# A change to a kernel

A Trainium2 kernel in Tile. Each change is traced through the code before it is run; then its result is given, and at the end why.

## The inputs

From the reference program:

~~~python
kernel_name = 'mk_adj_preln_d2_adj_512_d2737d'
def setup_inputs(seed: int = 0):
    np.random.seed(seed)
    _w = jnp.asarray
    def _rec_inputs():
        import jax
        import jax.numpy as jnp
        _gk = jax.random.key(seed)
        x = 7.22e-05 + 1 * jax.random.normal(jax.random.fold_in(_gk, 1), (64, 256, 512), jnp.float32)
        _a = jax.random.bernoulli(jax.random.fold_in(_gk, 2), 0.03125, (256, 256))
        _af = _a.astype(jnp.float32)
        adj = _af
        return x, adj
    x, adj = _rec_inputs()
    def _L0_gnn_setup():
        import jax, jax.numpy as jnp
        import numpy as np
        B, N, D = (8, 2048, 512)
        key = jax.random.key(seed)
        k1, k2, k3, k4, k5 = jax.random.split(key, 5)
        neuron_states = jax.random.normal(k1, (B, N, D), dtype=jnp.float32)
        adjacency = jax.random.randint(k2, (N, N), 0, 2).astype(jnp.float32)
        scale = 1.0 / np.sqrt(D)
        Wq = jax.random.normal(k3, (D, D), dtype=jnp.float32) * scale
        Wk = jax.random.normal(k4, (D, D), dtype=jnp.float32) * scale
        Wv = jax.random.normal(k5, (D, D), dtype=jnp.float32) * scale
        return {'neuron_states': neuron_states, 'adjacency': adjacency, 'Wq': Wq, 'Wk': Wk, 'Wv': Wv}
    _L0_gnn_all = _L0_gnn_setup()
    _L0_gnn_in = {k: v for k, v in _L0_gnn_all.items() if k in ('Wq', 'Wk', 'Wv', )}
    del _L0_gnn_all
    def _L1_gnn_setup():
        import jax, jax.numpy as jnp
        import numpy as np
        B, N, D, O = (8, 4096, 512, 512)
        key = jax.random.key(seed)
        k1, k2, k3, k4 = jax.random.split(key, 4)
        x = jax.random.normal(k1, (B, N, D), dtype=jnp.float32)
        adj = jax.random.uniform(k2, (N, N), dtype=jnp.float32)
        weight = jax.random.normal(k3, (D, O), dtype=jnp.float32) * 0.02
        bias = jax.random.normal(k4, (O,), dtype=jnp.float32) * 0.02
        return {'x': x, 'adj': adj, 'weight': weight, 'bias': bias}
    _L1_gnn_all = _L1_gnn_setup()
    _L1_gnn_in = {k: v for k, v in _L1_gnn_all.items() if k in ('weight', 'bias', )}
    del _L1_gnn_all
    return {
        "x": x,
        "adj": adj,
        "L0_gnn_Wq": _L0_gnn_in["Wq"],
        "L0_gnn_Wk": _L0_gnn_in["Wk"],
        "L0_gnn_Wv": _L0_gnn_in["Wv"],
        "L1_gnn_weight": _L1_gnn_in["weight"],
        "L1_gnn_bias": _L1_gnn_in["bias"],
    }
~~~

## The kernel

This version passes the check below.

~~~python
from contextlib import ExitStack
import concourse.bass as bass
import concourse.tile as tile
from concourse import mybir
from concourse.bass import ts
from concourse.masks import make_identity
from concourse._compat import with_exitstack
F32 = mybir.dt.float32
F32R = mybir.dt.float32r
I32 = mybir.dt.int32
AF = mybir.ActivationFunctionType
ALU = mybir.AluOpType
EngineType = mybir.EngineType
EPS = 1e-5
@with_exitstack
def kernel_body(
    ctx: ExitStack,
    tc: tile.TileContext,
    x: bass.AP,
    adj: bass.AP,
    wq: bass.AP,
    wk: bass.AP,
    wv: bass.AP,
    weight: bass.AP,
    bias: bass.AP,
    out: bass.AP,
):
    nc = tc.nc
    P = 128
    B, N, D = x.shape
    DC = D // P
    NC = N // P
    NB = 2
    TC = NB * NC
    T = NB * N
    NP = B // NB
    HD = D // 2
    HT_ = T // 2
    HC = DC // 2
    S = 32
    xs = x.rearrange("(i b) (c p) d -> i p b c d", b=NB, p=P)
    outs = out.rearrange("(i b) (c p) d -> i p b c d", b=NB, p=P)
    const = ctx.enter_context(tc.tile_pool(name="const", bufs=1))
    twice = ctx.enter_context(tc.tile_pool(name="twice", bufs=2))
    work = ctx.enter_context(tc.tile_pool(name="work", bufs=1))
    small = ctx.enter_context(tc.tile_pool(name="small", bufs=3))
    ps_m = ctx.enter_context(tc.tile_pool(name="ps_m", bufs=8, space=bass.MemoryType.PSUM))
    X, H, HL, G, V, R, H2, Y, HL2, Y2, second_h = ({} for _ in range(11))
    ring = [const.tile([P, NB, NC, D], F32, name=f"x_ring{n}") for n in range(5)]
    blocks = const.tile([P, TC, DC, P], F32, name="blocks")
    v_room = const.tile([P, D], F32, name="v_room")
    def load(i, queue=nc.sync):
        X[i] = ring[i % len(ring)]
        queue.dma_start(out=X[i], in_=xs[i])
    wq_sb = work.tile([P, DC, D], F32, tag="g", name="wq_sb")
    wk_sb = twice.tile([P, DC, D], F32, tag="v", name="wk_sb")
    wv_sb = work.tile([P, DC, D], F32, tag="h2", name="wv_sb")
    adj_sb = work.tile([P, NC, N], F32, tag="placed", name="adj_sb")
    w_sb = const.tile([P, DC, D], F32, name="w_sb")
    bias_bc = const.tile([P, D], F32, name="bias_bc")
    nc.scalar.dma_start(out=adj_sb, in_=adj.rearrange("(c p) n -> p c n", p=P))
    for e in range(DC):
        nc.sync.dma_start(out=wq_sb[:, e], in_=wq[e * P : (e + 1) * P, :])
        nc.scalar.dma_start(out=wk_sb[:, e], in_=wk[e * P : (e + 1) * P, :])
    load(0)
    ones = const.tile([P, 1], F32, name="ones")
    nc.gpsimd.memset(ones, 1.0)
    warm = work.tile([P, P], F32, tag="turned", name="warm")
    nc.gpsimd.memset(warm, 0.0)
    ident = const.tile([P, P], F32, name="ident")
    make_identity(nc, ident)
    def load_wv():
        nc.scalar.dma_start(out=wv_sb, in_=wv.rearrange("(c p) d -> p c d", p=P))
    def load_w_and_bias():
        nc.scalar.dma_start(out=w_sb, in_=weight.rearrange("(c p) d -> p c d", p=P))
        nc.scalar.dma_start(
            out=bias_bc, in_=bass.AP(tensor=bias.tensor, offset=bias.offset, ap=[[0, P], [1, D]])
        )
    def flat(t):
        return t.rearrange("p b c d -> p (b c) d")
    def right_blocks(w):
        return lambda j, k: w[:, j * HC : (j + 1) * HC, k * HD : (k + 1) * HD]
    def right_operands(b, t):
        sub = nc.vector.tensor_sub
        diff = t[3] if len(t) > 3 else b(0, 1)
        steps = [
            lambda: sub(t[1], b(1, 1), b(0, 1)),
            lambda: sub(diff, b(0, 1), b(0, 0)),
            lambda: sub(t[0], b(1, 1), diff),
            lambda: sub(t[2], b(1, 0), t[0]),
        ]
        return {1: b(0, 0), 2: b(1, 0), 3: b(1, 1), 4: t[2], 5: diff, 6: t[0], 7: t[1]}, steps
    def weight_operands(w, name):
        t = const.tile([P, 3, HC, HD], F32, name=f"{name}_t")
        return right_operands(right_blocks(w), [t[:, n] for n in range(3)])
    def second_right(right, name):
        factors, steps = {}, []
        for n in (2, 3):
            t = const.tile([P, 3, P], F32, name=f"{name}_t{n}")
            factors[n], more = right_operands(
                lambda j, k, f=right[n]: f[:, j, ts(k, P)], [t[:, r] for r in range(3)]
            )
            steps += more
        return factors, steps
    def run(steps):
        for step in steps:
            step()
    def left_blocks(at):
        return lambda i, j: at[:, j * HC : (j + 1) * HC, i]
    def left_factors(a, s):
        v = nc.vector
        total = s[3] if len(s) > 3 else a(1, 0)
        steps = [
            lambda: v.tensor_sub(s[0], a(0, 0), a(1, 0)),
            lambda: v.tensor_add(total, a(1, 0), a(1, 1)),
            lambda: v.tensor_sub(s[1], total, a(0, 0)),
            lambda: v.tensor_sub(s[2], a(0, 1), s[1]),
        ]
        return {1: a(0, 0), 2: a(0, 1), 3: s[2], 4: a(1, 1), 5: total, 6: s[1], 7: s[0]}, steps
    def left_operands(pool, at, tag, i):
        s = pool.tile([P, 3, HC, HT_], F32, tag=tag, name=f"{tag}_{i}")
        return left_factors(left_blocks(at), [s[:, n] for n in range(3)])
    def winograd_steps(product, take, early=False):
        bank_a = ps_m.tile([P, 512], F32, tag="pm", name="bank_a")
        bank_c = ps_m.tile([P, 512], F32, tag="pm", name="bank_c")
        bank_b = ps_m.tile([P, 512], F32, tag="pm", name="bank_b")
        order = [
            (bank_a, 1, True, 0, 0, True),
            (bank_c, 5, True, 1, 1, True),
            (bank_a, 6, False, 0, 1, True),
            (bank_c, 3, False, 0, 1, False),
            (bank_a, 7, False, 1, 1, False),
            (bank_b, 2, True, 0, 0, False),
            (bank_a, 4, False, 1, 0, True),
        ]
        if early:
            order.insert(1, order.pop(5))
        def step(bank, n, start, i, k, first):
            product(bank, n, start)
            take(i, k, bank, first)
        return [(lambda args=args: step(*args)) for args in order]
    def two_levels(product, take, matmul, add):
        bank_a = ps_m.tile([P, 512], F32, tag="pm", name="bank_a")
        bank_c = ps_m.tile([P, 512], F32, tag="pm", name="bank_c")
        bank_d = ps_m.tile([P, 512], F32, tag="pm", name="bank_d")
        bank_e = ps_m.tile([P, 512], F32, tag="pm", name="bank_e")
        by_k = bank_d.rearrange("p (k s n) -> p k s n", k=2, s=2)
        at_b, at_c = by_k[:, :, 0], by_k[:, :, 1]
        at_a = bank_e[:, : 2 * P].rearrange("p (k n) -> p k n", k=2)
        def both(at, n, start=False):
            for k in range(2):
                matmul(at[:, k], k + 2, n, start and k == 0)
        def a1():
            product(bank_a, 1, True)
            take(0, 0, bank_a, True)
        def c5():
            product(bank_c, 5, True)
            take(1, 1, bank_c, True)
        def a6():
            product(bank_a, 6, False)
            take(0, 1, bank_a, True)
        def c():
            take(0, 1, bank_c, False)
        def a7():
            product(bank_a, 7, False)
            take(1, 1, bank_a, False)
        def a4():
            product(bank_a, 4, False)
            take(1, 0, bank_a, True)
        def g1():
            both(at_a, 1, True)
            both(at_c, 5, True)
            add(0, 0, at_a)
            add(1, 1, at_c)
        def g2():
            both(at_a, 6)
            both(at_c, 3)
            add(0, 1, at_a)
        def g3():
            both(at_a, 7)
            both(at_b, 2)
            add(1, 1, at_a)
            add(0, None, bank_d)
        def g4():
            both(at_a, 4)
            add(1, 0, at_a)
        return dict(a1=a1, c5=c5, a6=a6, c=c, a7=a7, a4=a4, g1=g1, g2=g2, g3=g3, g4=g4)
    def winograd(product, take, side={}, early=False):
        run_steps(winograd_steps(product, take, early), side)
    def run_steps(steps, side):
        for at, step in enumerate(steps):
            step()
            run(side.get(at, ()))
    def product_tokens_moving(left, right):
        def product(bank, n, start):
            for e in range(HC):
                for d in range(HC):
                    nc.tensor.matmul(
                        bank[:, e * HT_ : (e + 1) * HT_], right[n][:, d, ts(e, P)], left[n][:, d, :],
                        start=(start and e == 0 and d == 0), stop=(d == HC - 1),
                        skip_group_check=True,
                    )
        return product
    def product_weights_moving(left, right):
        def product(bank, n, start):
            for b in range(NB):
                for d in range(HC):
                    nc.tensor.matmul(
                        bank[:, b * HD : (b + 1) * HD], left[n][:, d, ts(b, P)], right[n][:, d, :],
                        start=(start and b == 0 and d == 0), stop=(d == HC - 1),
                        skip_group_check=True,
                    )
        return product
    def product_of_tokens(left, right):
        def product(bank, n, start):
            for b in range(NB):
                for d in range(HC):
                    nc.tensor.matmul(
                        bank[:, ts(b, P)], right[n][:, d, ts(b, P)], left[n][:, d, ts(b, P)],
                        start=(start and b == 0 and d == 0), stop=(d == HC - 1),
                        skip_group_check=True,
                    )
        return product
    def norm(src):
        st = small.tile([P, TC, 6], F32, tag="st", name="st")
        mv = small.tile([P, TC, 2], F32, tag="mv", name="mv")
        rs = small.tile([P, TC], F32, tag="rs", name="rs")
        nb = small.tile([P, TC], F32, tag="nb", name="nb")
        def chunk(c):
            nc.vector.bn_stats(st[:, c, :], src[:, c, :])
            nc.vector.bn_aggr(mv[:, c, :], st[:, c, :])
        def root():
            nc.vector.tensor_scalar(rs, mv[:, :, 1], 0.0, EPS, op0=ALU.max, op1=ALU.add)
            nc.scalar.activation(rs, rs, AF.Sqrt)
        def end():
            nc.vector.reciprocal(rs, rs)
            nc.vector.scalar_tensor_tensor(nb, mv[:, :, 0], -1.0, rs, op0=ALU.mult, op1=ALU.mult)
        def relu(dst, c):
            nc.scalar.activation(
                dst, src[:, c, :], AF.Relu, bias=nb[:, c : c + 1], scale=rs[:, c : c + 1]
            )
        return [(lambda c=c: chunk(c)) for c in range(TC)], root, end, relu
    def norm_by_scalar(src):
        sm = small.tile([P, TC], F32, tag="sm", name="sm")
        sq = small.tile([P, TC], F32, tag="sq", name="sq")
        rs = small.tile([P, TC], F32, tag="rs", name="rs")
        nb = small.tile([P, TC], F32, tag="nb", name="nb")
        scratch = blocks.rearrange("p c d e -> p (c d e)")[:, 3 * D :]
        def total(c):
            nc.scalar.activation(scratch, src[:, c, :], AF.Copy, accum_out=sm[:, c : c + 1])
        def mean():
            nc.vector.tensor_single_scalar(sm, sm, -1.0 / D, op=ALU.mult)
        def square(c):
            nc.scalar.activation(
                scratch, src[:, c, :], AF.Square, bias=sm[:, c : c + 1], accum_out=sq[:, c : c + 1]
            )
        def root():
            nc.vector.tensor_scalar(sq, sq, 0.0, EPS * D, op0=ALU.max, op1=ALU.add)
            nc.scalar.activation(rs, sq, AF.Sqrt, scale=1.0 / D)
        def end():
            nc.vector.reciprocal(rs, rs)
            nc.vector.tensor_tensor(nb, sm, rs, ALU.mult)
        def relu(dst, c):
            nc.scalar.activation(
                dst, src[:, c, :], AF.Relu, bias=nb[:, c : c + 1], scale=rs[:, c : c + 1]
            )
        def each(f):
            return [(lambda c=c: f(c)) for c in range(TC)]
        return each(total), mean, each(square), root, end, relu
    def ln0(i):
        if i == 0:
            H[i] = blocks.rearrange("p c d e -> p c (d e)")
        else:
            H[i] = work.tile([P, TC, D], F32, tag="hy", name=f"h_{i}")
        h = H[i]
        chunks, root, end, relu = norm(flat(X[i]))
        return chunks, root, end, [(lambda c=c: relu(h[:, c, :], c)) for c in range(TC)]
    def relus_of_h(i, relu):
        H[i] = h = work.tile([P, TC, D], F32, tag="hy", name=f"h_{i}")
        return [(lambda c=c: relu(h[:, c, :], c)) for c in range(TC)]
    def new_ht(i):
        hh = twice.tile([P, DC * NC + 3 * HC, HT_], F32, tag="ht", name=f"ht_{i}")
        ht = hh[:, : DC * NC].rearrange("p (d h) n -> p d h n", h=NC)
        pair = hh[:, DC * NC : DC * NC + 2 * HC].rearrange("p (d e) n -> p d e n", e=2)
        HL[i], sums = left_factors(left_blocks(ht), [hh[:, DC * NC + 2 * HC :], pair[:, :, 1], pair[:, :, 0]])
        def second():
            room = work.tile([P, 4, 2, P], F32, tag="hs2", name=f"hs2_{i}")
            two = hh[:, HC * NC : DC * NC + 2 * HC].rearrange("p (w d e) n -> p w d e n", w=2, e=2)
            factors, steps = left_factors(
                lambda b, d: two[:, :, d, 0, ts(b, P)], [room[:, n] for n in range(4)]
            )
            HL2[i] = {k: {n: f[:, k - 2] for n, f in factors.items()} for k in (2, 3)}
            return steps
        second_h[i] = second
        return ht, sums
    def transposes_by_matmul(i):
        h = H.pop(i)
        ht, sums = new_ht(i)
        for d in range(DC):
            pt = ps_m.tile([P, T], F32, tag="pm", name="pt")
            for half in range(NC):
                for b in range(NB):
                    nc.tensor.transpose(
                        pt[:, ts(half * NB + b, P)], h[:, b * NC + half, ts(d, P)], ident
                    )
            nc.scalar.copy(ht[:, d].rearrange("p h t -> p (h t)"), pt)
        return sums
    def place_blocks(i):
        h = H.pop(i)
        hv = h.rearrange("p c (d e) -> p c d e", e=P)
        for j in range(P // S):
            for k in range(P // S):
                nc.sync.dma_start(
                    out=blocks[ts(j, S), :, :, ts(k, S)], in_=hv[ts(k, S), :, :, ts(j, S)]
                )
    def transpose_blocks(i):
        ht, sums = new_ht(i)
        by_half = blocks.rearrange("p (b h) d n -> p b h d n", b=NB)
        def step(d, half):
            nc.vector.transpose(
                ht[:, d, half].rearrange("p (b n) -> p b n", b=NB), by_half[:, :, half, d]
            )
        return [(lambda d=d, k=k: step(d, k)) for d in range(DC) for k in range(NC)], sums
    def g_product(i):
        g = work.tile([P, DC, NC, HT_], F32, tag="g", name=f"g_{i}")
        G[i] = g
        def take(t, k, bank, first):
            dst = g[:, k * HC : (k + 1) * HC, t, :]
            src = bank.rearrange("p (e t) -> p e t", e=HC)
            if first:
                nc.scalar.copy(dst, src)
            else:
                nc.vector.tensor_add(dst, src, dst)
        return product_tokens_moving(HL[i], m_right), take
    def project_g(i, side={}):
        winograd(*g_product(i), side)
    def g_by_two_levels(i):
        product, take = g_product(i)
        g = G[i].rearrange("p (k e) t n -> p k e t n", k=2)
        def matmul(out, k, n, start):
            nc.tensor.matmul(
                out, m_second[k][n], HL2[i][k][n], start=start, stop=True, skip_group_check=True
            )
        def add(b, e, sums):
            if e is None:
                dst, sums = G_all[:, :, 0, ts(b, P)], sums.rearrange("p (c n) -> p c n", c=DC)
            else:
                dst = g[:, :, e, 0, ts(b, P)]
            nc.vector.tensor_add(dst, sums, dst)
        G_all = G[i]
        return two_levels(product, take, matmul, add)
    def spare_blocks():
        room = blocks.rearrange("p c d e -> p (c d e)")
        return [room[:, ts(n, 512)].rearrange("p (a b) -> p a b", a=2) for n in range(3)]
    def g_operands(i, room=None):
        g = G[i]
        if room is None:
            t = work.tile([P, 3, HC, HT_], F32, tag="ys", name=f"gt_{i}")
            room = [t[:, n] for n in range(3)]
        G[i], steps = right_operands(lambda j, k: g[:, j * HC : (j + 1) * HC, k], room)
        return steps
    def v_products(i):
        V[i] = twice.tile([P, NB, NC, D], F32, tag="v", name=f"v_{i}")
        def take(t, k, bank, first):
            dst = V[i][:, :, t, k * HD : (k + 1) * HD]
            src = bank.rearrange("p (b e) -> p b e", b=NB)
            if first:
                nc.scalar.copy(dst, src)
            else:
                nc.vector.tensor_add(dst, src, dst)
        return product_weights_moving(HL[i], wv_right), take
    def project_v(i, side={}):
        winograd(*v_products(i), side)
    def second_weights_moving(left, right, x):
        def matmul(out, k, n, start):
            nc.tensor.matmul(
                out, left[k][n], right[k][n], start=start, stop=True, skip_group_check=True
            )
        def add(b, e, sums):
            if e is None:
                dst = x[:, b, 0, :]
            else:
                dst = x[:, b, 0, :].rearrange("p (k e n) -> p k e n", k=2, e=2)[:, :, e]
            nc.vector.tensor_add(dst, sums, dst)
        return matmul, add
    def v_by_two_levels(i):
        products = v_products(i)
        return two_levels(*products, *second_weights_moving(HL2[i], wv_second, V[i]))
    def scores(i, side={}, by_matmul=False, inside=False):
        left, right = HL.pop(i), G.pop(i)
        rel = work.tile([P, NB, NC, N], F32, tag="rel", name=f"rel_{i}")
        placed = work.tile([P, NB, NC, NC, P], F32, tag="placed", name=f"placed_{i}")
        turned = work.tile([P, NB, NC, NC, P], F32, tag="turned", name=f"turned_{i}")
        rn = small.tile([P, NB, NC], F32, tag="rn", name="rn")
        R[i] = turned, rel, placed
        def take(t, k, bank, first):
            dst = rel[:, :, k, ts(t, P)]
            src = bank[:, :HT_].rearrange("p (b m) -> p b m", b=NB)
            if first:
                nc.scalar.copy(dst, src)
            else:
                nc.vector.tensor_add(dst, src, dst)
        def mask(k):
            nc.vector.tensor_mul(
                rel[:, :, k], rel[:, :, k], adjt_sb[:, k : k + 1, :].to_broadcast([P, NB, N])
            )
        def square_sum(b, k):
            nc.scalar.activation(
                placed[:, b, k].rearrange("p t n -> p (t n)"), rel[:, b, k], AF.Square,
                accum_out=rn[:, b, k : k + 1],
            )
        def root():
            nc.scalar.activation(rn, rn, AF.Sqrt)
        def inverse():
            nc.vector.reciprocal(rn, rn)
        def scale(b, k):
            nc.scalar.activation(rel[:, b, k], rel[:, b, k], AF.Copy, scale=rn[:, b, k : k + 1])
        def place():
            rv = rel.rearrange("p b k (t m) -> p (b k t) m", m=P)
            pv = placed.rearrange("p b k t n -> p (b k t) n")
            for j in range(P // S):
                for k in range(P // S):
                    nc.sync.dma_start(out=pv[ts(j, S), :, ts(k, S)], in_=rv[ts(k, S), :, ts(j, S)])
        def turn(b, k):
            nc.vector.transpose(turned[:, b, :, k], placed[:, b, k])
        def each(f):
            return [(lambda b=b, k=k: f(b, k)) for k in range(NC) for b in range(NB)]
        def turn_at_once():
            for b in range(NB):
                pt = ps_m.tile([P, T], F32, tag="pm", name="pr")
                for t in range(NC):
                    for k in range(NC):
                        nc.tensor.transpose(
                            pt[:, ts(t * NC + k, P)], rel[:, b, k, ts(t, P)], ident
                        )
                nc.scalar.copy(turned[:, b].rearrange("p t k n -> p (t k n)"), pt)
        masks, squares = [lambda: mask(0), lambda: mask(1)], each(square_sum)
        if inside:
            side = by_slot(side, {5: masks[1:], 6: squares[2:]})
            masks, squares = masks[:1], squares[:2]
        winograd(product_of_tokens(left, right), take, side)
        if by_matmul:
            return masks, squares, root, inverse, rn, turn_at_once
        return (
            masks, squares, root, inverse, each(scale), place,
            each(turn),
        )
    def attend(i, side={}, scale=None):
        rel, v, xt = R.pop(i)[0], flat(V.pop(i)), flat(X[i])
        for b in range(NB):
            for n in range(NC):
                c = b * NC + n
                pm = ps_m.tile([P, 512], F32, tag="pm", name="pu")
                for m in range(NC):
                    nc.tensor.matmul(
                        pm[:, :D], rel[:, b, m, n], v[:, b * NC + m, :],
                        start=(m == 0), stop=(m == NC - 1),
                    )
                if scale is None:
                    nc.vector.tensor_add(xt[:, c, :], pm[:, :D], xt[:, c, :])
                else:
                    nc.vector.scalar_tensor_tensor(
                        xt[:, c, :], pm[:, :D], scale[:, b, n : n + 1], xt[:, c, :],
                        op0=ALU.mult, op1=ALU.add,
                    )
                run(side.get(c, ()))
    def attend_operands(i):
        turned, rel, placed = R.pop(i)
        v, spare = V.pop(i), placed.rearrange("p b k t n -> p (b k t n)")
        t = [
            r.rearrange("p (b n) -> p b n", b=NB) for r in (spare[:, :D], v_room, spare[:, D:])
        ]
        room = rel.rearrange("p b k m -> p (b k m)")
        left, left_steps = left_factors(
            lambda n, m: turned[:, :, m, n],
            [room[:, ts(j, HT_)].rearrange("p (b n) -> p b n", b=NB) for j in range(3)],
        )
        right, right_steps = right_operands(
            lambda m, k: v[:, :, m, ts(k, HD)], t
        )
        R[i] = left, right
        return right_steps, left_steps
    def attend_steps(i):
        xt, (left, right) = X[i], R.pop(i)
        def product(bank, n, start):
            for b in range(NB):
                nc.tensor.matmul(
                    bank[:, ts(b, HD)], left[n][:, b], right[n][:, b],
                    start=(start and b == 0), stop=True, skip_group_check=True,
                )
        def take(t, k, bank, first):
            dst = xt[:, :, t, ts(k, HD)]
            nc.vector.tensor_add(dst, bank.rearrange("p (b e) -> p b e", b=NB), dst)
        return winograd_steps(product, take)
    def attend_and_v(i, mixed, v, side):
        one, five, six, three, seven, two, four = attend_steps(i)
        run_steps([
            lambda: run([one, mixed["g4"]]),
            lambda: run([five, v["g1"]]),
            lambda: run([six, v["a7"]]),
            lambda: run([three, v["g2"]]),
            lambda: run([two, v["a4"]]),
            lambda: run([seven, v["g3"]]),
            lambda: run([four, v["g4"]]),
        ], side)
    def ln1(i, exact):
        xt = flat(X[i])
        chunks, root, end, relu = norm(xt)
        H2[i] = work.tile([P, 2, TC, D], F32R if exact else F32, tag="h2", name=f"h2_{i}")
        dst, whole_h = H2[i], {}
        if not exact:
            H2[i] = dst[:, 0]
        def relu_of(c):
            if exact:
                if not whole_h:
                    room = work.tile([P, 2, D], F32, tag="turned", name="h2c")
                    whole_h.update((n, room[:, n % 2]) for n in range(TC))
            relu(whole_h[c] if exact else dst[:, 0, c, :], c)
        def upper(c):
            if exact:
                nc.scalar.copy(dst[:, 0, c, :], whole_h[c])
        def lower(c):
            if exact:
                nc.vector.tensor_sub(dst[:, 1, c, :], whole_h[c], dst[:, 0, c, :].bitcast(F32))
        def each(f):
            return [(lambda c=c: f(c)) for c in range(TC)]
        return chunks, root, end, each(relu_of), each(upper), each(lower)
    def add_bias(i):
        xt = flat(X[i])
        add = nc.gpsimd.tensor_tensor
        return [
            (lambda c=c: add(xt[:, c, :], xt[:, c, :], bias_bc, ALU.add)) for c in range(TC)
        ]
    def gather_steps(i, exact):
        h2 = H2.pop(i)
        if exact:
            terms = [(h2[:, s], adjt_r[:, m, :], m) for m in range(NC) for s in range(2)]
        else:
            terms = [(h2, adjt_sb[:, m, :], m) for m in range(NC)]
        y = work.tile([P, DC, NC, NB, P], F32, tag="hy", name=f"yt_{i}")
        def step(b, d0):
            pm = ps_m.tile([P, 2, N], F32, tag="pm", name="py")
            for d in range(2):
                for n, (left, right, m) in enumerate(terms):
                    nc.tensor.matmul(
                        pm[:, d, :], left[:, b * NC + m, ts(d0 + d, P)], right,
                        start=(n == 0), stop=(n == len(terms) - 1),
                    )
            nc.scalar.copy(
                y[:, d0 : d0 + 2, :, b, :], pm.rearrange("p d (h n) -> p d h n", h=NC)
            )
        Y[i], sums = left_operands(work, y.rearrange("p d h b n -> p d h (b n)"), "ys", i)
        return [(lambda b=b, d0=d0: step(b, d0)) for d0 in range(0, DC, 2) for b in range(NB)], sums
    def gather(i, exact, side={}):
        steps, sums = gather_steps(i, exact)
        run_steps(steps, side)
        return sums
    def second_of_y(i, pool_tag="h2"):
        room = work.tile([P, 2, 3, P], F32, tag=pool_tag, name=f"ys2_{i}")
        factors, steps = {}, []
        for k in (2, 3):
            factors[k], more = left_factors(
                lambda b, d, f=Y[i][k]: f[:, d, ts(b, P)], [room[:, k - 2, n] for n in range(3)]
            )
            steps.append(more)
        Y2[i] = factors
        return steps[0][:2] + steps[1][:2] + steps[0][2:] + steps[1][2:]
    def mix_by_two_levels(i):
        xt = X.pop(i)
        last = i + 1 == NP
        def take(t, k, bank, first):
            block = (slice(None), slice(None), t, slice(k * HD, (k + 1) * HD))
            nc.vector.tensor_add(xt[block], bank.rearrange("p (b e) -> p b e", b=NB), xt[block])
            if last and (t, k) not in ((0, 0), (0, 1)):
                taken.append((t, k))
                if taken.count((t, k)) == (2 if k else 1):
                    nc.sync.dma_start(out=outs[i][block], in_=xt[block])
        taken = []
        product = product_weights_moving(Y.pop(i), w_right)
        matmul, add = second_weights_moving(Y2.pop(i), w_second, xt)
        steps = two_levels(product, take, matmul, add)
        def third():
            steps_g3()
            if last:
                nc.sync.dma_start(out=outs[i][:, 0, 0, :], in_=xt[:, 0, 0, :])
        def fourth():
            steps_g4()
            if last:
                nc.sync.dma_start(out=outs[i][:, 1, 0, :], in_=xt[:, 1, 0, :])
            else:
                nc.gpsimd.dma_start(out=outs[i], in_=xt)
        steps_g3, steps_g4 = steps["g3"], steps["g4"]
        steps.update(g3=third, g4=fourth)
        return steps
    def by_slot(*works):
        side = {}
        for work_items in works:
            for n, items in work_items.items():
                side[n] = side.get(n, []) + list(items)
        return side
    def layer_1(parts):
        root, end, relus, uppers, lowers = parts
        return {
            0: [root, end, relus[0], relus[1]],
            1: [uppers[0], uppers[1]],
            2: [lowers[0], relus[2], lowers[1], relus[3]],
            3: [uppers[2], uppers[3]],
            4: [lowers[2]],
            5: [lowers[3]],
        }
    def before_pairs():
        root_table = small.tile([P, 1], F32, tag="rt", name="root_table")
        nc.scalar.activation(root_table, ones, AF.Sqrt)
        pz = ps_m.tile([P, 512], F32, tag="pm", name="pz")
        for _ in range(8):
            nc.tensor.matmul(pz[:, :P], warm, warm, start=True, stop=True)
        m_left, left_steps = left_operands(
            work, wq_sb.rearrange("p c (h n) -> p c h n", h=NC), "ys", "m"
        )
        wk_t = work.tile([P, 4, HC, HD], F32, tag="hy", name="wk_t")
        m_factors, right_steps = right_operands(right_blocks(wk_sb), [wk_t[:, n] for n in range(4)])
        low = work.tile([P, NC * N], I32, tag="rel", name="low")
        stats, root, end, relus = ln0(0)
        def look():
            nc.vector.tensor_single_scalar(
                low, adj_sb.rearrange("p c n -> p (c n)").bitcast(I32), 0xFFF, op=ALU.bitwise_and
            )
            nc.vector.tensor_reduce(low_max, low, axis=mybir.AxisListType.X, op=ALU.max)
            pf = ps_m.tile([P, 512], F32, tag="pm", name="pf")
            nc.tensor.matmul(pf[0:1, 0:1], low_max, ones, start=True, stop=True)
            nc.vector.tensor_copy(low_any, pf[0:1, 0:1])
        def transpose_adj():
            pt = ps_m.tile([P, 512], F32, tag="pm", name="pta")
            for m in range(NC):
                for n in range(NC):
                    nc.tensor.transpose(
                        pt[:, m * N + n * P : m * N + (n + 1) * P], adj_sb[:, n, ts(m, P)], ident
                    )
            nc.scalar.copy(adjt_sb, pt[:, : NC * N].rearrange("p (m n) -> p m n", m=NC))
        def transpose_wv():
            for d in range(DC):
                pt = ps_m.tile([P, 512], F32, tag="pm", name="ptw")
                for e in range(DC):
                    nc.tensor.transpose(pt[:, ts(e, P)], wv_sb[:, e, ts(d, P)], ident)
                if d < HC:
                    nc.scalar.copy(wvt_sb[:, d, :], pt[:, :D])
                else:
                    nc.vector.tensor_copy(wvt_sb[:, d, :], pt[:, :D])
        def take(t, k, bank, first):
            dst = m_sb[:, t * HC : (t + 1) * HC, k * HD : (k + 1) * HD]
            src = bank.rearrange("p (c e) -> p c e", c=HC)
            if first:
                nc.scalar.copy(dst, src)
            else:
                nc.vector.tensor_add(dst, src, dst)
        look()
        transpose_adj()
        run([right_steps[1], left_steps[0], left_steps[1]])
        winograd(product_weights_moving(m_left, m_factors), take, {
            0: [load_wv],
            1: [left_steps[2], right_steps[2]],
            2: stats[0:2] + [lambda: load(1, nc.scalar)],
            3: [left_steps[3]] + stats[2:4] + [root, right_steps[0], lambda: load(2, nc.scalar)],
            4: [end] + relus + [right_steps[3]],
            5: m_steps[0:3] + [transpose_wv],
            6: m_steps[3:4],
        }, early=True)
    adjt_sb = const.tile([P, NC, N], F32, name="adjt_sb")
    adjt_r = const.tile([P, NC, N], F32R, name="adjt_r")
    low_max = const.tile([P, 1], F32, name="low_max")
    low_any = const.tile([1, 1], I32, name="low_any")
    m_sb = const.tile([P, DC, D], F32, name="m_sb")
    wvt_sb = const.tile([P, DC, D], F32, name="wvt_sb")
    m_right, m_steps = weight_operands(m_sb, "m")
    wv_right, wv_steps = weight_operands(wvt_sb, "wv")
    w_right, w_steps = weight_operands(w_sb, "w")
    m_second, m_second_steps = second_right(m_right, "m2")
    wv_second, wv_second_steps = second_right(wv_right, "wv2")
    w_second, w_second_steps = second_right(w_right, "w2")
    in_order = {EngineType.PE, EngineType.DVE, EngineType.Activation}
    with tc.manual_schedule(engines=in_order):
        before_pairs()
    inexact = nc.values_load(low_any[0:1, 0:1], min_val=0, max_val=P * 0xFFF)
    assert NP > 5
    def pairs(exact):
        with tc.manual_schedule(engines=in_order):
            state = first_pairs(exact)
            for i in range(1, NP - 3):
                state = steady(i, exact, *state)
            last_pairs(exact, *state)
    def g_and_v(i, side):
        g, v = g_by_two_levels(i), v_by_two_levels(i)
        run_steps([
            g["a1"], g["c5"], lambda: run([g["a6"], g["g1"]]), v["a1"],
            lambda: run([g["c"], g["a7"], g["g2"]]), v["c5"], lambda: run([g["a4"], g["g3"]]),
        ], side)
        return g, v
    def mix_and_v(i, g, v, side):
        m = mix_by_two_levels(i)
        run_steps([
            m["a1"], m["c5"], lambda: run([m["a6"], m["c"]]), lambda: run([m["g1"], v["a6"]]),
            lambda: run([m["a7"], m["g2"], g["g4"], v["c"]]), lambda: run([m["a4"], m["g3"]]),
        ], side)
        return m
    def first_pairs(exact):
        sums = transposes_by_matmul(0)
        stats, root, end, relus = ln0(1)
        run(sums)
        project_g(0, {
            0: stats[0:1] + [lambda: load(3, nc.scalar)],
            1: stats[1:2] + [lambda: load(4, nc.scalar)],
            2: stats[2:4] + [root, load_w_and_bias], 3: [end] + relus,
            4: wv_steps[0:2], 5: wv_steps[2:3], 6: wv_steps[3:4],
        })
        place_blocks(1)
        turned1, sums1 = transpose_blocks(1)
        gs = g_operands(0)
        stats, root, end, relus = ln0(2)
        project_v(0, {
            0: gs[0:2], 1: gs[2:3] + stats[0:1], 2: gs[3:4] + stats[1:2], 3: stats[2:3],
            4: stats[3:4] + [root], 5: [end], 6: turned1[0:2],
        })
        masks, squares, norm_root, inverse, scales, place, turns = scores(0, {
            0: turned1[2:4], 1: turned1[4:6], 2: turned1[6:8], 3: relus[0:1] + sums1[0:1],
            4: relus[1:2] + sums1[1:2], 5: relus[2:3], 6: relus[3:4],
        })
        place_blocks(2)
        stats, root, end, relus = ln0(3)
        project_g(1, {
            0: sums1[2:4] + masks[0:1], 1: masks[1:2] + squares[0:2] + stats[0:1],
            2: squares[2:4] + stats[1:2], 3: [norm_root] + stats[2:3],
            4: [inverse] + scales + [place] + stats[3:4] + [root], 5: [end] + w_steps[0:2],
            6: w_steps[2:4] + w_second_steps[0:4],
        })
        gs = g_operands(1)
        turned2, sums2 = transpose_blocks(2)
        project_v(1, {
            0: gs[0:2], 1: gs[2:3] + turned2[0:2], 2: gs[3:4] + turned2[2:4] + relus[0:2],
            3: turned2[4:6] + relus[2:4],
            4: turned2[6:8] + m_second_steps[0:4],
            5: m_second_steps[4:8] + turns[0:2], 6: turns[2:4],
        })
        place_blocks(3)
        masks, squares, norm_root, inverse, scales, place, turns = scores(1, {
            0: sums2[0:1], 1: sums2[1:2], 2: sums2[2:3], 3: sums2[3:4], 4: w_second_steps[4:8],
        })
        stats, *parts = ln1(0, exact)
        h_second = second_h.pop(2)()
        attend(0, by_slot({c: [stats[c]] for c in range(TC)}, {
            0: masks[0:1], 1: masks[1:2] + squares[0:2], 2: squares[2:4] + [norm_root],
        }))
        turned3, sums3 = transpose_blocks(3)
        if exact:
            nc.vector.tensor_copy(adjt_r, adjt_sb)
        g, v = g_and_v(2, by_slot(layer_1(parts), {
            1: h_second + [inverse], 2: turned3[0:4], 3: scales + [place] + turned3[4:8],
            4: add_bias(0), 5: sums3[0:2],
        }))
        v_steps, rel_steps = attend_operands(1)
        y_products, y_steps = gather_steps(0, exact)
        run_steps(y_products, {
            0: wv_second_steps[0:4], 1: wv_second_steps[4:8], 2: y_steps[0:1], 3: v_steps[0:1],
        })
        y_second = second_of_y(0)
        totals, mean, row_squares, *norm0 = norm_by_scalar(flat(X[4]))
        run(y_steps[1:2])
        mixed = mix_and_v(0, g, v, {
            0: y_steps[2:4] + totals[0:2], 1: y_second[0:4] + totals[2:4],
            2: y_second[4:8] + [mean] + row_squares[0:2], 3: v_steps[1:2] + row_squares[2:4],
            4: turns + rel_steps[0:2] + norm0[0:2], 5: rel_steps[2:4] + v_steps[2:3] + sums3[2:4],
        })
        return norm0[2], v_steps[3:4], mixed, v
    def steady(i, exact, relu0, v_last, mixed, v):
        gs = g_operands(i + 1)
        relus0 = relus_of_h(i + 3, relu0)
        stats, root, end, relus, uppers, lowers = ln1(i, exact)
        halves = [stats[b * NC + t] for t in range(NC) for b in range(NB)]
        attend_and_v(i, mixed, v, {
            0: relus0[0:2] + v_last, 1: relus0[2:4] + gs[0:1], 2: gs[1:2],
            3: gs[2:3], 4: gs[3:4] + halves[0:1], 5: halves[1:2],
        })
        place_blocks(i + 3)
        if i + 4 < NP:
            load(i + 4)
        HL2.pop(i + 1)
        h_second = second_h.pop(i + 2)()
        masks, squares, norm_root, inverse, scales, place, turns = scores(i + 1, {
            0: halves[2:3], 1: halves[3:4] + h_second[0:1], 2: [root] + h_second[1:4],
            3: [end] + relus[0:1], 4: relus[1:2],
        }, inside=True)
        turned, sums = transpose_blocks(i + 3)
        v_steps, rel_steps = attend_operands(i + 1)
        g, v = g_and_v(i + 2, {
            0: masks + squares + [norm_root] + turned[0:4] + [inverse] + scales + [place],
            1: uppers[0:2] + lowers[0:2],
            2: relus[2:4],
            3: uppers[2:4] + turned[4:8],
            4: lowers[2:3] + sums[0:1] + add_bias(i),
            5: lowers[3:4] + sums[1:3], 6: sums[3:4] + v_steps[0:1],
        })
        y_products, y_steps = gather_steps(i, exact)
        run_steps(y_products, {0: v_steps[1:2], 2: y_steps[0:1], 3: turns})
        y_second = second_of_y(i)
        totals, row_squares, mean, root0, end0, relu0 = [], [], [], [], [], None
        if i + 4 < NP:
            totals, *middle, relu0 = norm_by_scalar(flat(X[i + 4]))
            mean, row_squares, root0, end0 = [middle[0]], middle[1], [middle[2]], [middle[3]]
        run(y_steps[1:2])
        mixed = mix_and_v(i, g, v, {
            0: y_steps[2:4] + totals[0:2], 1: y_second[0:4] + totals[2:4],
            2: y_second[4:8] + mean + row_squares[0:2],
            3: rel_steps[0:2] + row_squares[2:4], 4: root0 + rel_steps[2:4] + end0,
            5: v_steps[2:3],
        })
        return relu0, v_steps[3:4], mixed, v
    def last_pairs(exact, relu0, v_last, mixed, v):
        a, b, c = NP - 3, NP - 2, NP - 1
        gs = g_operands(b)
        stats, root, end, relus, uppers, lowers = ln1(a, exact)
        halves = [stats[e * NC + t] for t in range(NC) for e in range(NB)]
        attend_and_v(a, mixed, v, {
            0: v_last, 1: gs[0:1], 2: gs[1:2], 3: gs[2:3], 4: gs[3:4] + halves[0:1],
            5: halves[1:2],
        })
        h_second = second_h.pop(c)()
        masks, squares, norm_root, inverse, scales, place, turns = scores(b, {
            0: halves[2:3], 1: halves[3:4] + h_second[0:1], 2: [root] + h_second[1:4],
            3: [end] + relus[0:1], 4: relus[1:2],
        }, inside=True)
        g, v = g_and_v(c, {
            0: masks + squares + [norm_root, inverse] + scales + [place],
            1: uppers[0:2] + lowers[0:2],
            2: relus[2:4],
            3: uppers[2:4],
            4: lowers[2:3] + add_bias(a),
            5: lowers[3:4],
        })
        y_steps = gather(a, exact)
        g["g4"]()
        gs = g_operands(c, spare_blocks())
        run_steps([v["a6"], v["g1"], v["a7"], v["g2"], v["a4"], v["g3"]], {
            0: gs[0:2] + [v["c"]], 1: gs[2:3], 2: gs[3:4], 3: y_steps[0:1], 4: y_steps[1:3],
            5: y_steps[3:4] + turns,
        })
        y_second = second_of_y(a, "hs2")
        masks, squares, norm_root, inverse, rn, turn_at_once = scores(
            c, {0: [v["g4"]], 1: y_second[0:4], 2: y_second[4:8]}, by_matmul=True
        )
        stats, *parts = ln1(b, exact)
        attend(b, by_slot({n: [stats[n]] for n in range(TC)}, {
            0: masks[0:1], 1: masks[1:2] + squares[0:2], 2: squares[2:4], 3: [norm_root],
        }))
        m = mix_by_two_levels(a)
        root, end, relus, uppers, lowers = parts
        run_steps([
            m["a1"], m["c5"], lambda: run([m["a6"], m["c"]]), m["g1"], m["a7"], m["g2"], m["a4"],
            m["g3"],
        ], {
            0: [root], 1: [inverse, end] + relus[0:2], 2: uppers[0:2],
            3: lowers[0:1] + relus[2:3], 4: lowers[1:2] + relus[3:4],
            5: uppers[2:4] + add_bias(b), 6: lowers[2:3], 7: lowers[3:4],
        })
        turn_at_once()
        m["g4"]()
        y_products, y_steps = gather_steps(b, exact)
        run_steps(y_products, {2: y_steps[0:1]})
        y_second = second_of_y(b, "hs2")
        stats, *parts = ln1(c, exact)
        attend(c, {
            0: [stats[0], y_steps[1]], 1: [stats[1], y_steps[2]], 2: [stats[2], y_steps[3]],
            3: [stats[3]],
        }, rn)
        m = mix_by_two_levels(b)
        root, end, relus, uppers, lowers = parts
        run_steps([
            m["a1"], m["c5"], lambda: run([m["a6"], m["c"]]), m["g1"], m["a7"], m["g2"], m["a4"],
            m["g3"],
        ], {
            0: y_second[0:4] + [root], 1: y_second[4:8] + [end] + relus[0:2] + uppers[0:2],
            3: lowers[0:1] + relus[2:3], 4: lowers[1:2] + relus[3:4],
            5: uppers[2:4] + add_bias(c), 6: lowers[2:3], 7: lowers[3:4],
        })
        y_products, y_steps = gather_steps(c, exact)
        run_steps(y_products, {0: [m["g4"]], 2: y_steps[0:1]})
        y_second = second_of_y(c, "hs2")
        run(y_steps[1:2])
        m = mix_by_two_levels(c)
        run_steps([
            m["a1"], m["c5"], m["g1"], lambda: run([m["a6"], m["c"]]), m["g2"], m["a7"], m["g3"],
            m["a4"], m["g4"],
        ], {0: y_steps[2:4] + y_second[0:4] + y_second[4:8]})
    first = dict(X), H[0]
    with tc.If(inexact < 1) as either:
        pairs(True)
    X.update(first[0])
    H[0] = first[1]
    with either.Else():
        pairs(False)
_INS = ["x", "adj", "L0_gnn_Wq", "L0_gnn_Wk", "L0_gnn_Wv", "L1_gnn_weight", "L1_gnn_bias"]
_OUTS = [((64, 256, 512), "float32")]
def kernel(**inputs):
    import numpy as _np
    import concourse.bacc as _bacc
    import concourse.tile as _tile
    from concourse import mybir as _mybir
    from concourse.bass_utils import run_bass_kernel_spmd as _run
    nc = _bacc.Bacc("TRN2", target_bir_lowering=False, num_devices=1)
    arrays, args = {}, []
    for name in _INS:
        a = _np.ascontiguousarray(inputs[name])
        arrays[f"in_{name}_dram"] = a
        args.append(nc.dram_tensor(f"in_{name}_dram", a.shape, _mybir.dt.from_np(a.dtype), kind="ExternalInput").ap())
    for i, (shape, dtype) in enumerate(_OUTS):
        dt = _mybir.dt.from_np(_np.dtype(dtype))
        args.append(nc.dram_tensor(f"out_{i}_dram", shape, dt, kind="ExternalOutput").ap())
    with _tile.TileContext(nc) as tc:
        kernel_body(tc, *args)
    r = _run(nc, [arrays], core_ids=[0])
    got = tuple(r.results[0][f"out_{i}_dram"] for i in range(len(_OUTS)))
    return got[0]
~~~

## The check

Each version is built for the chip and then run in the instruction-level simulator with its race detector on. The run must end, and the outputs must be finite and agree with the reference within bounds. A version can fail by a data race, a semaphore race, a deadlock, NaN or inf, wrong values, a read of memory that it has not written, or a refusal by the build. The simulator fills memory that was never written with NaN and refuses most reads of bytes that still belong to an earlier tile. Tile gives a tile its slot at its first write; tiles of one tag take their slots in the order in which the code first writes them, while other ready work may be reordered; a deadlock over slots is found when the kernel is built.

## Change 1, to the kernel above

~~~diff
--- before.py
+++ after.py
@@ -80,9 +80,10 @@
         return t.rearrange("p b c d -> p (b c) d")
     def right_blocks(w):
         return lambda j, k: w[:, j * HC : (j + 1) * HC, k * HD : (k + 1) * HD]
-    def right_operands(b, t):
-        sub = nc.vector.tensor_sub
+    def right_operands(b, t, engine=nc.vector):
         diff = t[3] if len(t) > 3 else b(0, 1)
+        def sub(out, x, y):
+            engine.tensor_tensor(out, x, y, ALU.subtract)
         steps = [
             lambda: sub(t[1], b(1, 1), b(0, 1)),
             lambda: sub(diff, b(0, 1), b(0, 0)),
@@ -98,7 +99,7 @@
         for n in (2, 3):
             t = const.tile([P, 3, P], F32, name=f"{name}_t{n}")
             factors[n], more = right_operands(
-                lambda j, k, f=right[n]: f[:, j, ts(k, P)], [t[:, r] for r in range(3)]
+                lambda j, k, f=right[n]: f[:, j, ts(k, P)], [t[:, r] for r in range(3)], nc.gpsimd
             )
             steps += more
         return factors, steps
@@ -614,8 +615,12 @@
         pz = ps_m.tile([P, 512], F32, tag="pm", name="pz")
         for _ in range(8):
             nc.tensor.matmul(pz[:, :P], warm, warm, start=True, stop=True)
-        m_left, left_steps = left_operands(
-            work, wq_sb.rearrange("p c (h n) -> p c h n", h=NC), "ys", "m"
+        m_rooms = work.tile([P, 3, HC, HT_], F32, tag="ys", name="m_rooms")
+        m_room = work.tile([P, 4, 2, P], F32, tag="hs2", name="m_room")
+        m_room = m_room.rearrange("p a b n -> p (a b n)")[:, : HC * HT_]
+        m_left, left_steps = left_factors(
+            left_blocks(wq_sb.rearrange("p c (h n) -> p c h n", h=NC)),
+            [m_rooms[:, n] for n in range(3)] + [m_room.rearrange("p (c n) -> p c n", c=HC)],
         )
         wk_t = work.tile([P, 4, HC, HD], F32, tag="hy", name="wk_t")
         m_factors, right_steps = right_operands(right_blocks(wk_sb), [wk_t[:, n] for n in range(4)])
@@ -655,12 +660,12 @@
                 nc.vector.tensor_add(dst, src, dst)
         look()
         transpose_adj()
-        run([right_steps[1], left_steps[0], left_steps[1]])
+        run([right_steps[1], left_steps[1]])
         winograd(product_weights_moving(m_left, m_factors), take, {
-            0: [load_wv],
-            1: [left_steps[2], right_steps[2]],
-            2: stats[0:2] + [lambda: load(1, nc.scalar)],
-            3: [left_steps[3]] + stats[2:4] + [root, right_steps[0], lambda: load(2, nc.scalar)],
+            0: [load_wv, left_steps[2], right_steps[2]],
+            1: [left_steps[3], left_steps[0]],
+            2: [right_steps[0]] + stats[0:1] + [lambda: load(1, nc.scalar)],
+            3: stats[1:4] + [root, lambda: load(2, nc.scalar)],
             4: [end] + relus + [right_steps[3]],
             5: m_steps[0:3] + [transpose_wv],
             6: m_steps[3:4],
@@ -730,19 +735,20 @@
             0: sums1[2:4] + masks[0:1], 1: masks[1:2] + squares[0:2] + stats[0:1],
             2: squares[2:4] + stats[1:2], 3: [norm_root] + stats[2:3],
             4: [inverse] + scales + [place] + stats[3:4] + [root], 5: [end] + w_steps[0:2],
-            6: w_steps[2:4] + w_second_steps[0:4],
-        })
+            6: w_steps[2:4],
+        })
+        run(m_second_steps + w_second_steps)
         gs = g_operands(1)
         turned2, sums2 = transpose_blocks(2)
         project_v(1, {
             0: gs[0:2], 1: gs[2:3] + turned2[0:2], 2: gs[3:4] + turned2[2:4] + relus[0:2],
             3: turned2[4:6] + relus[2:4],
-            4: turned2[6:8] + m_second_steps[0:4],
-            5: m_second_steps[4:8] + turns[0:2], 6: turns[2:4],
+            4: turned2[6:8], 5: turns[0:2], 6: turns[2:4] + sums2[0:1],
         })
         place_blocks(3)
+        run(wv_second_steps)
         masks, squares, norm_root, inverse, scales, place, turns = scores(1, {
-            0: sums2[0:1], 1: sums2[1:2], 2: sums2[2:3], 3: sums2[3:4], 4: w_second_steps[4:8],
+            0: sums2[1:2], 1: sums2[2:3], 2: sums2[3:4],
         })
         stats, *parts = ln1(0, exact)
         h_second = second_h.pop(2)()
@@ -753,13 +759,13 @@
         if exact:
             nc.vector.tensor_copy(adjt_r, adjt_sb)
         g, v = g_and_v(2, by_slot(layer_1(parts), {
-            1: h_second + [inverse], 2: turned3[0:4], 3: scales + [place] + turned3[4:8],
-            4: add_bias(0), 5: sums3[0:2],
+            1: h_second + [inverse], 2: turned3[0:4], 3: scales + [place],
+            4: add_bias(0) + turned3[4:6], 5: turned3[6:8], 6: sums3[0:1],
         }))
         v_steps, rel_steps = attend_operands(1)
         y_products, y_steps = gather_steps(0, exact)
         run_steps(y_products, {
-            0: wv_second_steps[0:4], 1: wv_second_steps[4:8], 2: y_steps[0:1], 3: v_steps[0:1],
+            0: sums3[1:3], 1: sums3[3:4], 2: y_steps[0:1], 3: v_steps[0:1],
         })
         y_second = second_of_y(0)
         totals, mean, row_squares, *norm0 = norm_by_scalar(flat(X[4]))
@@ -767,7 +773,7 @@
         mixed = mix_and_v(0, g, v, {
             0: y_steps[2:4] + totals[0:2], 1: y_second[0:4] + totals[2:4],
             2: y_second[4:8] + [mean] + row_squares[0:2], 3: v_steps[1:2] + row_squares[2:4],
-            4: turns + rel_steps[0:2] + norm0[0:2], 5: rel_steps[2:4] + v_steps[2:3] + sums3[2:4],
+            4: turns + rel_steps[0:2] + norm0[0:2], 5: rel_steps[2:4] + v_steps[2:3],
         })
         return norm0[2], v_steps[3:4], mixed, v
     def steady(i, exact, relu0, v_last, mixed, v):
@@ -853,17 +859,15 @@
         m = mix_by_two_levels(a)
         root, end, relus, uppers, lowers = parts
         run_steps([
-            m["a1"], m["c5"], lambda: run([m["a6"], m["c"]]), m["g1"], m["a7"], m["g2"], m["a4"],
-            m["g3"],
+            m["a1"], m["c5"], m["a6"], m["g1"], lambda: run([m["a7"], m["c"]]), m["g2"],
+            turn_at_once, m["a4"], m["g3"],
         ], {
             0: [root], 1: [inverse, end] + relus[0:2], 2: uppers[0:2],
-            3: lowers[0:1] + relus[2:3], 4: lowers[1:2] + relus[3:4],
-            5: uppers[2:4] + add_bias(b), 6: lowers[2:3], 7: lowers[3:4],
-        })
-        turn_at_once()
-        m["g4"]()
+            4: lowers[0:2] + relus[2:4], 6: uppers[2:4] + add_bias(b), 7: lowers[2:3],
+            8: lowers[3:4],
+        })
         y_products, y_steps = gather_steps(b, exact)
-        run_steps(y_products, {2: y_steps[0:1]})
+        run_steps(y_products, {0: [m["g4"]], 2: y_steps[0:1]})
         y_second = second_of_y(b, "hs2")
         stats, *parts = ln1(c, exact)
         attend(c, {
@@ -873,12 +877,11 @@
         m = mix_by_two_levels(b)
         root, end, relus, uppers, lowers = parts
         run_steps([
-            m["a1"], m["c5"], lambda: run([m["a6"], m["c"]]), m["g1"], m["a7"], m["g2"], m["a4"],
+            m["a1"], m["c5"], m["a6"], m["g1"], lambda: run([m["a7"], m["c"]]), m["g2"], m["a4"],
             m["g3"],
         ], {
             0: y_second[0:4] + [root], 1: y_second[4:8] + [end] + relus[0:2] + uppers[0:2],
-            3: lowers[0:1] + relus[2:3], 4: lowers[1:2] + relus[3:4],
-            5: uppers[2:4] + add_bias(c), 6: lowers[2:3], 7: lowers[3:4],
+            4: lowers[0:2] + relus[2:4], 5: uppers[2:4] + add_bias(c), 7: lowers[2:4],
         })
         y_products, y_steps = gather_steps(c, exact)
         run_steps(y_products, {0: [m["g4"]], 2: y_steps[0:1]})
@@ -886,9 +889,9 @@
         run(y_steps[1:2])
         m = mix_by_two_levels(c)
         run_steps([
-            m["a1"], m["c5"], m["g1"], lambda: run([m["a6"], m["c"]]), m["g2"], m["a7"], m["g3"],
-            m["a4"], m["g4"],
-        ], {0: y_steps[2:4] + y_second[0:4] + y_second[4:8]})
+            m["a1"], m["c5"], m["a6"], m["g1"], lambda: run([m["a7"], m["c"]]), m["g2"], m["a4"],
+            m["g3"], m["g4"],
+        ], {0: y_steps[2:4], 1: y_second})
     first = dict(X), H[0]
     with tc.If(inexact < 1) as either:
         pairs(True)
~~~

### Trace

**Step 1. The hunks.**
- `right_operands` gains `engine=nc.vector`; `sub` becomes `engine.tensor_tensor(out, x, y, ALU.subtract)`.
- `second_right` passes `nc.gpsimd`; it touches `m2`/`wv2`/`w2` rooms, `m_sb`, `wvt_sb`, `w_sb`.
- `before_pairs`: `m_rooms` (tag "ys"), `m_room` (tag "hs2", 1024 elements, 512 used); `total` gets its own room; side slots move.
- `first_pairs`: the second-level weight steps run in two bulk calls; `sums2`, `turned3`, `sums3` move.
- `last_pairs`, mix of `a`: nine steps, with `turn_at_once` between `g2` and `a4`; relu, upper and lower slots move; `g4` goes inside the gather of `b`. Tags "turned", "hy", "pm".
- Mix of `b`: `c` joins `a7`; slots move.
- Mix of `c`: new order, `y_second` in slot 1.

**Step 2. Is the GpSimd subtraction legal?** All operands are slices of `const` SBUF tiles, fp32, [128, 128], starting at partition 0. PSUM, which the Trainium skill says GpSimd cannot touch, is not involved. `diff` is written in place over `b(0, 1)` at identical addresses, and every chain stays on its own partitions, so no core reads another core's output. Legal.

**Step 3. Does the in-place `diff` spoil a block still needed?** `second_right` overwrites part of `right[2]` and `right[3]`, that is, b(1,0) and b(1,1). The one-level products 2 and 3 need those blocks intact.
- For `m`, the last one-level use is `project_g(1)`, just before `run(m_second_steps + w_second_steps)`.
- For `wv` it is `project_v(1)`, just before `run(wv_second_steps)`.
- `w` has no one-level product at all, and `w_steps[2:4]`, which read b(1,1) and b(1,0), sit in slot 6 of `project_g(1)`.

`two_levels` asks only for first-level factors 1, 5, 6, 7 and 4. Cross-engine write-after-read is covered by tracked dependencies. The order is kept.

**Step 4. `before_pairs` by hand.** `early=True` gives products 1, 2, 5, 6, 3, 7, 4 in slots 0 to 6.
- 5 needs `total` and `diff`: `left_steps[1]` and `right_steps[1]` run first.
- 6 needs `s[1]` and `t[0]`: `left_steps[2]`, `right_steps[2]` in slot 0.
- 3 needs `s[2]`: `left_steps[3]` in slot 1.
- 7 needs `s[0]` and `t[1]`: `left_steps[0]` in slot 1, `right_steps[0]` in slot 2.
- 4 needs `t[2]`: `right_steps[3]` in slot 4.

`left_steps[0]` now follows `left_steps[1]`; it reads a(1,0), which is no longer overwritten because `len(s)` is 4. `m_room` viewed as c=2, n=256 matches a block's [128, 2, 256]. Statistics 0 and 1:4 all precede `root`. Nothing is read before its write.

**Step 5. `first_pairs` moves.** `turned2` is complete by slot 4 of `project_v(1)`, so `sums2[0]` in slot 6 reads written data; `sums2[1..3]` follow in `scores(1)` slots 0 to 2, before `second_h.pop(2)()`. `turned3[0:4]`, `[4:6]`, `[6:8]` are in slots 2, 4 and 5; `sums3[0]` in slot 6 needs chunks 0 and 1, and `sums3[1]`, in the gather, needs the rest. The dropped `sums3[2:4]` reappear as `[1:3]` and `[3:4]`. All eight `turned2` transposes still come before `place_blocks(3)`.

**Step 6. Mix of `a`: are the arithmetic and banks sound?** `c` only adds `bank_c`, which `c5` filled, and the mix's `take` always adds, so its position after `a7` is free. `g1` to `g4` keep their order. Four mix banks plus two "pr" tiles fit the 8 slots of "pm".

**Step 7. Does `turn_at_once` find the "turned" slot free?** `work` has `bufs=1`, so tag "turned" has one slot. Two tiles of it meet here.
- `turned_c`: `tile()` was called in `scores(c, ...)`, but its first write is `nc.scalar.copy(turned[:, b]...` in `turn_at_once`.
- `h2c` of pair `b`, with `exact` true: `room = work.tile([P, 2, D], F32, tag="turned", name="h2c")`, made and first written by `relus[0]` in slot 1.

The Activation order around it, exact branch:
- slot 1: `relus[0]`, `relus[1]` write `h2c`, halves 0 and 1;
- slot 2: `uppers[0:2]` read it;
- slot 4: `relus[2:4]` rewrite both halves, after `lowers[0:2]` on Vector;
- step 6: `turn_at_once` copies `pr` into `turned_c`;
- slot 6, after step 6: `uppers[2:4]`, `nc.scalar.copy(dst[:, 0, c, :], whole_h[c])`, read `h2c` halves 0 and 1;
- slots 7 and 8: `lowers[2]`, `lowers[3]` on Vector read `h2c` too, and they also need those uppers.

The copy in step 6 needs the slot, and the slot is released only when every accessor of `h2c` is done, `uppers[2]` and `uppers[3]` included. These stand behind that copy on Activation.

**Step 8. Can anything reorder them?** `in_order` contains `EngineType.Activation`, and `pairs` runs under `tc.manual_schedule(engines=in_order)`, so the copy stays ahead of the uppers. The skill also has ScalarE as strict FIFO. Before the change `turn_at_once()` stood after the whole `run_steps`, behind `lowers[3]`, so `h2c` was finished. No second buffer exists. The wait is circular: copy, release of `h2c`, `uppers[2:4]`, copy. Whether the data takes the exact branch does not matter to the build: `pairs(True)` is traced whatever `inexact` is. In `pairs(False)` no `h2c` exists, and the cycle is absent there.

**Step 9. `g4` inside the gather of `b`.** `g4` reads second-level factor 4, which for k=2 lies in `yt_a` (tag "hy", one slot), while `y_products[0]` first writes `yt_b`. That write is an Activation copy, waiting on `yt_a`'s release; `g4`'s matmuls come next on TensorE and wait only on Vector's adds for `g3`. Neither they nor those adds need that copy, so this wait resolves.

**Step 10. Mixes of `b` and `c`.** For `b`, `lowers[0:2]` precede `relus[2:4]`, which reuse the halves, and no "turned" tile is written inside the mix. For `c`, `y_steps[2:4]` in slot 0 precede `y_second` in slot 1, which alters Y[2] in place; `a6` at step 2 and `g1` at step 3 have their factors. `c` runs at step 4, before the store in `g3`. Both hold.

**Step 11. Weighing.** One fault stands: in the exact branch, the copies of `turn_at_once` into `turned_c` need the only "turned" slot, while `uppers[2:4]`, which still read `h2c`, are queued behind them on an engine whose order is fixed. It is certain on every schedule, and a slot cycle is met at build time, before any value is computed. The forecast is a deadlock.

Verdict before the run: it deadlocks (chance of passing: 3 in 100).

### Result

The version deadlocked.

~~~text
DeadlockException: Deadlock detected!
Tile turned_31_12834 (needed by I-12976, InstTensorCopy from kernel.py::437) is waiting for a slot of tag 'turned' of pool 'work' (bufs=1); all of that tag's slots are held by h2c_12940.
If the tiles on a line above must be live at the same time, raise bufs= for their tag or give some of them another tag.
  line 919, in kernel: with _tile.TileContext(nc) as tc:
~~~

## Trying a fix

Step 7 found this fault, and step 8 closed its cycle: `turned_31_12834` is its `turned_c`, I-12976 a copy in `turn_at_once`, and h2c_12940 holds the only buffer (bufs=1). A repair must queue `uppers[2:4]` and `lowers[2:4]` before that copy; slot 5 does so and keeps `turn_at_once` inside the mix.

~~~diff
--- before.py
+++ after.py
@@ -864,6 +864,5 @@
         ], {
             0: [root], 1: [inverse, end] + relus[0:2], 2: uppers[0:2],
-            4: lowers[0:2] + relus[2:4], 6: uppers[2:4] + add_bias(b), 7: lowers[2:3],
-            8: lowers[3:4],
+            4: lowers[0:2] + relus[2:4], 5: uppers[2:4] + lowers[2:4], 6: add_bias(b),
         })
         y_products, y_steps = gather_steps(b, exact)
~~~

All readers of `h2c` now precede `turn_at_once` in code. Its copies wait for `lowers[3]` on Vector, which needs only the uppers ahead on Activation and the adds of `g2`, whose matmuls are ahead on TensorE, so the wait ends. `relus[2:4]` still precede their uppers. Four mix banks and two "pr" tiles fit eight slots. The remaining risk is a later fault that the build never reached, such as one in `pairs(False)` or a race; it looks small. Chance of passing: 88 in 100.

The patched version passed the check.

The run confirms that moving the four readers ends the slot wait, and that no later fault showed when both branches were built or when `pairs(True)` was run. `adj` holds only 0.0 and 1.0, so `look` finds no low bit set and `pairs(False)` was built but not run. The patched version was not run on a chip. The patch cures the fault for the check. It queues `uppers[2:4]` and `lowers[2:4]` ahead of `turn_at_once` and keeps the rest of the change. The sentence "A repair must queue `uppers[2:4]` and `lowers[2:4]` before that copy" is too strict: only the uppers share the copy's engine, and the lowers on Vector do not wait for the copy. Moving `turn_at_once` back behind the mix would also end the cycle, and the message names more bufs or another tag, if SBUF has the room.

## Why change 1 failed

Tile frees a slot only after every accessor of its holder, and with bufs=1 the next tile waits for that. The single buffer comes from the code and the message; the fixed Activation order comes from `in_order` under `tc.manual_schedule`. Before the change, `turn_at_once()` stood after the whole `run_steps`, so every upper and lower of pair `b` was already issued.

On a chip. The build stops while the instructions are being ordered, so no program exists and nothing reaches a chip.

The trace in hindsight. Steps 7 and 8 decided it, and hold.

Step 3 is false in "`w` has no one-level product at all": `mix_by_two_levels` builds `product_weights_moving(Y.pop(i), w_right)` and runs products 1, 5, 6, 7 and 4. What `w` lacks is one-level products 2 and 3, so the step's conclusion holds.

Step 10 is false in "no "turned" tile is written inside the mix" of `b`: in the exact branch `relus[0:2]` in slot 1 make and first write the `h2c` of pair `c`, a tile of tag "turned". It waits only for `turned_c`, whose last readers are the matmuls of `attend(c, ...)` before the mix, so the step's conclusion holds.

The patched version keeps the GpSimd subtractions, the moves in `before_pairs` and `first_pairs`, and step 9's placement of `g4` in the gather of `b`. Its run passed with all of them together, which settles those doubts for the check.

To carry over. When a change moves the first write of a tile earlier, or an access to an earlier tile of its tag later, list the tiles of that tag and their last accesses. With bufs=1, no access to the holder may wait for that write, whether it stands behind the write on the same in-order engine or depends on it through another engine.
